# Transformer layer with self-attention, cross-attention and feed-forward, then second cross-attention

A Trainium2 kernel in raw Bass, and a series of changes to it. Each change is traced through the code, then its result is given.

The kernel handles 16 batches of 56 tokens in a row of `nc.Block()` sections, each holding one instruction list per engine. Self-attention runs over eight tiles of two batches, with buffers doubled by `slot`: the scalar engine stages `Qp` and `Xd`, GpSimd lays `Kbd` and `Vbd`, the tensor engine multiplies into PSUM, and the vector engine drains the scores and values. Cross-attention runs per batch over 12 chunks of 125 context rows; the scalar engine writes exponentials into the `NPB` slots of `Pb`, and `values` consumes them on the tensor engine. The context is split into fp16 high and low halves that are stored in `c_halves` and reloaded for the second cross-attention. Inside a block, counting semaphores order the engines, while the end of a block separates its compute from the next block's, as `stage(0, 0)` relies on when it reads `SQT` without a wait.

## The inputs

The reference program's inputs, by name, type and shape:

~~~text
x: float32 [16, 56, 128]
ctx_768: float32 [16, 1500, 96]
L0_xattn_w_qkv: float32 [128, 384]
L0_xattn_b_qkv: float32 [384]
L0_xattn_w_so: float32 [128, 128]
L0_xattn_b_so: float32 [128]
L0_xattn_w_q: float32 [128, 128]
L0_xattn_b_q: float32 [128]
L0_xattn_w_k: float32 [96, 128]
L0_xattn_b_k: float32 [128]
L0_xattn_w_v: float32 [96, 128]
L0_xattn_b_v: float32 [128]
L0_xattn_w_co: float32 [128, 128]
L0_xattn_b_co: float32 [128]
L0_xattn_w1: float32 [128, 512]
L0_xattn_b1: float32 [512]
L0_xattn_w2: float32 [512, 512]
L0_xattn_b2: float32 [512]
L0_xattn_w3: float32 [512, 128]
L0_xattn_b3: float32 [128]
L0_xattn_ln_g: float32 [128]
L0_xattn_ln_b: float32 [128]
L1_xattn_Wq: float32 [128, 1024]
L1_xattn_Wk: float32 [96, 1024]
L1_xattn_Wv: float32 [96, 1024]
L1_xattn_Wo: float32 [1024, 128]
L1_xattn_bo: float32 [128]
L1_xattn_gamma: float32 [128]
L1_xattn_beta: float32 [128]
~~~

## The kernel

This version passes the check below. Parts that the changes do not touch are left out, as marked.

~~~python
from contextlib import ExitStack
import numpy as np
import concourse.bass as bass
from concourse import mybir
from concourse.alu_op_type import AluOpType as ALU
ACT = mybir.ActivationFunctionType
AX = mybir.AxisListType
F32 = mybir.dt.float32
F16 = mybir.dt.float16
BF16 = mybir.dt.bfloat16
B, SQ, D = 16, 56, 128
SK, DC = 1500, 96
H = 16
DH0, DH1 = 8, 64
FF = 512
EPS = 1e-5
TOK = B * SQ
TP = 2 * SQ
NT = B // 2
HALF = TOK // 2
NQ = H * SQ
KC = 125
NC = SK // KC
SP = 500
NSP = SK // SP
G = 4
GH = H // G
PAIRS = H // 2
SCALE0 = DH0 ** -0.5
SCALE1 = DH1 ** -0.5
QT = NQ // 128
MR = 2 * QT
ON = 100
WS = 64.0
LIFT = 10 * float(np.log(2.0))
TWO_ONES = float(np.array(0x3C003C00, np.uint32).view(np.float32))
# ... lines 37 to 47 left out
def wait_for(eng, sem, count):
    if isinstance(count, int) and count <= 0:
        return
    eng.wait_ge(sem, count)
def spread(ap, dim, n):
    shape = list(ap.shape)
    return ap.unsqueeze(dim).broadcast_to(shape[:dim] + [n] + shape[dim:])
def over_pairs(eng, body, before=(), last=1):
# ... lines 56 to 62 left out
    for i in range(NT - last, NT):
        body(i, 0)
        body(i, 1)
def inside(i, par, ahead):
    return not isinstance(i, int) or 0 <= 2 * i + par + ahead < B
def program(nc, table, x, ctx_768, w_qkv, b_qkv, w_so, b_so, w_q, b_q, w_k, b_k, w_v, b_v, w_co, b_co,
            w1, b1, w2, b2, w3, b3, ln_g, ln_b, Wq, Wk, Wv, Wo, bo, gamma, beta, out):
    with ExitStack() as ctx:
        def sb_in(stack, name, shape, dt=F32):
            return stack.enter_context(nc.sbuf_tensor(name, shape, dt))
        def sb(name, shape, dt=F32):
            return sb_in(ctx, name, shape, dt)
        def sem(name):
            return ctx.enter_context(nc.semaphore(name))
        PS = ctx.enter_context(nc.psum_tensor("PS", [128, 8, 512], F32))
        tab = sb("tab", [128, C_END])
        ident = tab[:, C_ID:C_M4]
        X = sb("X", [TP, NT, D])
# ... lines 81 to 97 left out
        wq = sb("wq", [D, D])
        bq = sb("bq", [D, 1])
        wkv = sb("wkv", [DC + 1, 2, D])
        wkv16 = sb("wkv16", [DC + 1, 2, 2, D], F16)
        Qall = sb("Qall", [D, TOK], F16)
        Qrest = sb("Qrest", [D, TOK], F16)
        Q16 = sb("Q16", [96, G, TOK], F16)
        Wqk = sb("Wqk", [D, H, DC])
        cross = ExitStack()
        NPB = 4
        LAG0 = 2
        TURN = 72
        cx = sb_in(cross, "cx", [KC, 2, NC, DC])
        cHi = sb_in(cross, "cHi", [DC + 1, 2, SK], F16)
        cLo = sb_in(cross, "cLo", [DC, 2, SK], F16)
        KH = sb_in(cross, "KH", [D, 2, 2, SK], F16)
        Kst = sb_in(cross, "Kst", [96 + MR, 2, G, SK], F16)
        Vst = sb_in(cross, "Vst", [KC, 2, NC, PAIRS, 32])
        m_part = sb_in(cross, "m_part", [128, QT, NSP])
# ... lines 117 to 125 left out
        c_halves = nc.dram_tensor("c_halves", (B, 2, DC, SK), F16, kind="Internal").ap()
        k_halves = nc.dram_tensor("k_halves", (2, D, 2, SK), F16, kind="Internal").ap()
# ... lines 128 to 137 left out
        T_BANK, K_BANK, V_BANK = (WB, WB2, WB), (WB2, WB, WB2), WB2
        V_AT = {7: 0, 9: 1, 12: 2}
        PIECES = [(t, part) for part in range(NSP) for t in range(QT)]
        NPC = len(PIECES)
        BESIDE = [range(min(2 * c, NPC), min(2 * c + 2, NPC)) for c in range(NC + LAG0)]
# ... lines 143 to 145 left out
        SQT = sb_in(first, "SQT", [D, B, SQ])
        SKT = sb_in(first, "SKT", [D, B, SQ])
# ... lines 148 to 156 left out
        PT = sb_in(selfa, "PT", [TP, PAIRS, 128])
# ... lines 158 to 164 left out
        SB = 6
        def load_context(sp, i, par, ahead):
            slot, pair, n = (par + ahead) % 2, i + (par + ahead) // 2, i * 2 + par + ahead
            wait_for(sp, ct_turned, (n - 1) * 3)
            sp.dma_start(cx[:, slot], ctx_768[n].rearrange("(p c) d -> p c d", c=NC)).then_inc(cx_in[slot], 16)
        def store_context(sp, i, par, ahead):
            slot, n = (par + ahead) % 2, i * 2 + par + ahead
            sp.wait_ge(ct_split, n * 3 + 3)
            at = bass.ds(n, 1)
            sp.dma_start(c_halves[at, 0].rearrange("b p k -> p b k"), cHi[0:DC, slot:slot + 1, :]).then_inc(c_out, 16)
            sp.dma_start(c_halves[at, 1].rearrange("b p k -> p b k"), cLo[:, slot:slot + 1, :]).then_inc(c_out, 16)
        def lay_keys(sp, i, par, ahead):
            slot, n = (par + ahead) % 2, i * 2 + par + ahead
            def lay(part):
# ... lines 179 to 189 left out
        LOOP, BESIDE_Q, OPEN = range(3)
        def work_bank(banks, k, mode):
            if mode == OPEN:
                return 4 + k
            return (4, 5, 2)[k] if mode == BESIDE_Q else banks[k]
        def turn_context(pe, i, par, k, mode=LOOP):
            slot, pair, n = par, i + 1, i * 2 + par + 2
            if k == 0:
# ... lines 198 to 242 left out
        def keep_context(act, i, par, k, mode=LOOP):
            n, bank = i * 2 + par + 2, work_bank(T_BANK, k, mode)
            act.wait_ge(ct_turned, n * 3 + k + 1)
            if k == 0:
                wait_for(act, c_out, (n - 1) * 32)
            nc.scalar.copy(cHi[0:DC, par, k * SP:(k + 1) * SP], PS[0:DC, bank, 0:SP]).then_inc(ct_kept, 1)
# ... lines 249 to 253 left out
        def keep_keys(act, i, par, k, mode=LOOP):
# ... lines 255 to 258 left out
            nc.scalar.activation(KH[:, par, 0, k * SP:(k + 1) * SP], PS[:, bank, 0:SP], ACT.Identity, scale=1 / WS).then_inc(k_high, 1)
        def split_keys(dve, i, par, k, mode=LOOP):
            n, bank = i * 2 + par + 2, work_bank(K_BANK, k, mode)
            dve.wait_ge(k_high, n * 3 + k + 1)
            nc.vector.scalar_tensor_tensor(out=KH[:, par, 1, k * SP:(k + 1) * SP], in0=PS[:, bank, 0:SP], scalar=1 / WS,
                                           in1=KH[:, par, 0, k * SP:(k + 1) * SP], op0=ALU.mult, op1=ALU.subtract).then_inc(k_split, 1)
        def lay_queries(pool, i, par):
            nc.gpsimd.tensor_tensor(Qmx[:, par].rearrange("p (h q) -> p h q", h=H),
                                    Qall[:].rearrange("p (b q) -> p b q", b=B)[:, bass.ds(i * 2 + par + 2, 1), :].broadcast_to([D, H, SQ]),
                                    spread(tab[:, C_M16:C_MV], 2, SQ), ALU.mult).then_inc(qmx_laid, 1)
        def lay_own_keys(t, slot, j):
            nc.gpsimd.tensor_tensor(Kbd[:, slot, j], SKT[:, bass.ds(t * 2 + j, 1), :].broadcast_to([D, H // 2, SQ]),
                                    spread(tab[:, C_M8:C_END], 2, SQ), ALU.mult).then_inc(s_kbd, 1)
        table_in, x_in, qkv_in, bqk_in, bv_in, wkv_in, later_in = (
            sem("table_in"), sem("x_in"), sem("qkv_in"), sem("bqk_in"), sem("bv_in"), sem("wkv_in"), sem("later_in"))
# ... lines 274 to 276 left out
        with nc.Block() as block:
            @block.sync
            def _(sp):
                sp.dma_start(tab[:], table).then_inc(table_in, 16)
                sp.dma_start(X[:], x.rearrange("b q d -> (b q) d").rearrange("(t p) d -> p t d", p=TP)).then_inc(x_in, 16)
                sp.dma_start(wqkv[:], w_qkv).then_inc(qkv_in, 16)
                sp.dma_start(bqk[:], b_qkv[0:2 * D].rearrange("(s p) -> p s", p=D), allow_slow_non_contiguous=True).then_inc(bqk_in, 16)
                load_context(sp, -1, 0, 2)
                for which, (weight, bias) in enumerate(((w_k, b_k), (w_v, b_v))):
                    sp.dma_start(wkv[0:DC, which, :], weight).then_inc(wkv_in, 16)
                    sp.dma_start(wkv[DC:DC + 1, which, :], bias.unsqueeze(0)).then_inc(wkv_in, 16)
                sp.dma_start(rows[:, R_BV, :], b_qkv[2 * D:3 * D].partition_broadcast(TP)).then_inc(bv_in, 16)
                load_context(sp, -1, 0, 3)
            @block.gpsimd
            def _(pool):
                nc.gpsimd.memset(Vst[:, :, :, :, 16:32], 0.0).then_inc(v_zero, 1)
                pool.wait_ge(v_zero, 1)
                nc.gpsimd.memset(Vst[:, :, :, :, 16:17], 1.0).then_inc(ones_set, 1)
                pool.wait_ge(ones_set, 1)
                nc.gpsimd.memset(Kst[96:96 + MR].bitcast(F32), TWO_ONES).then_inc(ones_set, 1)
                pool.wait_ge(ones_set, 2)
                pool.wait_ge(qk_kept, 1)
                for j in range(2):
                    lay_own_keys(0, 0, j)
            @block.tensor
            def _(pe):
                pe.wait_ge(table_in, 16)
                pe.wait_ge(x_in, 16)
                for t in range(NT):
                    mm = pe.transpose(PS[:, t // 4, (t % 4) * TP:(t % 4 + 1) * TP], X[:, t, :], ident[0:TP, 0:TP])
                    if t % 4 == 3:
                        mm.then_inc(x_turned, 1)
                pe.wait_ge(qkv_in, 16)
                for half in range(2):
                    pe.wait_ge(x_kept, half + 1)
                    for s in (1, 0):
                        pe.matmul(PS[:, 2 * s + half, 0:HALF], wqkv[:, s * D:(s + 1) * D],
                                  T128[:, half * HALF:(half + 1) * HALF], start=True, stop=True).then_inc(qk_made, 1)
                    if half == 0:
                        for k in range(NSP):
                            turn_context(pe, -1, 0, k, mode=OPEN)
            @block.vector
            def _(dve):
                nc.vector.memset(Qp[:], 0.0).then_inc(qp_zero, 1)
                nc.vector.memset(cHi[DC:DC + 1].bitcast(F32), TWO_ONES).then_inc(ct_ones, 1)
                nc.vector.memset(Os[:, 4 * SQ:], 0.0).then_inc(zeros_set, 1)
                nc.vector.memset(an[:], 0.0).then_inc(zeros_set, 1)
                for half in range(2):
                    dve.wait_ge(x_turned, half + 1)
                    nc.vector.tensor_copy(T128[:, half * HALF:(half + 1) * HALF], PS[:, half, 0:HALF]).then_inc(x_kept, 1)
                for slot in range(2):
                    for j in range(2):
                        nc.vector.tensor_copy(Vbd[:, slot, j, :, 16:18], spread(tab[0:TP, C_MV:C_M8], 1, PAIRS)).then_inc(s_ones, 1)
                dve.wait_ge(bqk_in, 16)
                for half in range(2):
                    for at, (s, rows_of) in enumerate(((1, SKT), (0, SQT))):
                        dve.wait_ge(qk_made, 2 * half + at + 1)
                        nc.vector.tensor_scalar(rows_of[:, half * (B // 2):(half + 1) * (B // 2)].rearrange("p b q -> p (b q)"), PS[:, 2 * s + half, 0:HALF],
                                                bqk[:, s:s + 1], None, ALU.add).then_inc(qk_kept, 1)
                    if half == 0:
                        for k in range(NSP):
                            split_context(dve, -1, 0, k, mode=OPEN)
                dve.wait_ge(wkv_high, 1)
                nc.vector.scalar_tensor_tensor(out=wkv16[:, :, 1, :], in0=wkv[:], scalar=WS, in1=wkv16[:, :, 0, :],
                                               op0=ALU.mult, op1=ALU.subtract).then_inc(wkv_split, 1)
            @block.scalar
            def _(act):
                act.wait_ge(wkv_in, 64)
                nc.scalar.activation(wkv16[:, :, 0, :], wkv[:], ACT.Identity, scale=WS).then_inc(wkv_high, 1)
                for k in range(NSP):
                    keep_context(act, -1, 0, k, mode=OPEN)
        LATER = 19
        def row(k):
            return spread(rows[:, k, :], 1, NT)
        def over_tiles(eng, step):
            step(0, 0)
            step(1, 1)
            with eng.Fori(1, NT // 2 - 1) as i:
                step(i * 2, 0)
                step(i * 2 + 1, 1)
            for t in range(NT - 2, NT + 2):
                step(t, t % 2)
        def there(t, ahead):
            return not isinstance(t, int) or 0 <= t + ahead < NT
        with nc.Block() as block:
            @block.sync
            def _(sp):
                store_context(sp, -1, 0, 2)
                lay_keys(sp, -1, 0, 2)
                for k, row in ((R_SO, b_so), (R_CO, b_co), (R_B3, b3), (R_G, ln_g), (R_B, ln_b), (R_BO, bo)):
                    sp.dma_start(rows[:, k, :], row.partition_broadcast(TP)).then_inc(later_in, 16)
                for k, column in enumerate((ln_g, ln_b, gamma, beta)):
                    sp.dma_start(gains[:, k:k + 1], column.unsqueeze(1)).then_inc(later_in, 16)
                sp.dma_start(wso[:], w_so).then_inc(later_in, 16)
                sp.dma_start(wco[:], w_co).then_inc(later_in, 16)
                sp.dma_start(wq[:], w_q).then_inc(later_in, 16)
                sp.dma_start(bq[:], b_q.unsqueeze(1)).then_inc(later_in, 16)
                sp.dma_start(w1s[:], w1).then_inc(later_in, 16)
                sp.dma_start(w2s[:], w2.rearrange("(k p) n -> p k n", p=128)).then_inc(later_in, 16)
                sp.dma_start(w3s[:], w3.rearrange("(k p) n -> p k n", p=128)).then_inc(later_in, 16)
                sp.dma_start(b1s[:], b1.rearrange("(k p) -> p k", p=128), allow_slow_non_contiguous=True).then_inc(later_in, 16)
                sp.dma_start(b2s[:], b2.rearrange("(k p) -> p k", p=128), allow_slow_non_contiguous=True).then_inc(later_in, 16)
                sp.wait_ge(later_in, 16 * LATER)
            @block.gpsimd
            def _(pool):
                def step(t, slot):
                    if there(t, 0) and not (isinstance(t, int) and t == 0):
                        wait_for(pool, s_scores, t * 2 - 2)
                        for j in range(2):
                            lay_own_keys(t, slot, j)
                    if there(t, -1):
                        pool.wait_ge(s_vkept, t)
                        wait_for(pool, s_pv, t - 2)
                        for j in range(2):
                            v = nc.gpsimd.tensor_tensor(
                                Vbd[:, 1 - slot, j, :, 0:16].rearrange("p a (b c) -> p a b c", b=2),
                                V2[:, 1 - slot, j].rearrange("p (a b c) -> p a b c", a=PAIRS, b=2),
                                spread(spread(tab[0:TP, C_MV:C_M8], 1, PAIRS), 3, DH0), ALU.mult)
                        v.then_inc(s_vbd, 1)
                over_tiles(pool, step)
                pool.wait_ge(later_in, 16 * LATER)
                nc.gpsimd.tensor_tensor(X[:], X[:], row(R_SO), ALU.add).then_inc(s_biased, 1)
            @block.scalar
            def _(act):
                def stage(t, slot):
                    nc.scalar.copy(Qp[:, slot, :, 0:SQ], SQT[:, bass.ds(t * 2, 2), :]).then_inc(s_staged, 1)
                    nc.scalar.copy(Xd[:, slot], spread(T128[:].rearrange("p (b q) -> p b q", b=B)[:, bass.ds(t * 2, 2), :], 2, 2)).then_inc(s_staged, 1)
                def step(t, slot):
                    if there(t, -2):
                        act.wait_ge(s_aoT, t - 1)
                        nc.scalar.copy(att[:].rearrange("p (b q) -> p b q", b=B)[:, bass.ds(t * 2 - 4, 2), :],
                                       PS[:, SB, 256:384].rearrange("p (j q) -> p j q", j=2)[:, :, 0:SQ]).then_inc(s_att, 1)
                    if there(t, 1):
                        wait_for(act, s_v, t)
                        wait_for(act, s_scores, t * 2)
                        stage(t + 1, 1 - slot)
                    if there(t, -1):
                        for half in range(2):
                            act.wait_ge(s_turned, t * 2 - 1 + half)
                            nc.scalar.copy(PT[:, 4 * half:4 * half + 4].rearrange("p b c -> p (b c)"), PS[0:TP, 4 + half, :]).then_inc(s_pt, 1)
                    if isinstance(t, int) and t == 0:
                        for k in range(NSP):
                            keep_keys(act, -1, 0, k, mode=OPEN)
                    if there(t, 0):
                        act.wait_ge(s_sm, t + 1)
                        nc.scalar.activation(Pe[:, slot], Sm[:, slot], ACT.Exp, scale=SCALE0).then_inc(s_exp, 1)
                stage(0, 0)
                over_tiles(act, step)
            @block.tensor
            def _(pe):
                def own_values(t, slot):
                    pe.wait_ge(s_staged, t * 2 + 2)
                    wait_for(pe, s_vkept, t)
                    wait_for(pe, s_sm, t - 1)
                    pe.wait_ge(s_kbd, t * 2 + 2)
                    for j in range(2):
                        mm = pe.matmul(PS[0:TP, 7, j * D:(j + 1) * D], Xd[:, slot, j], wqkv[:, 2 * D:3 * D], start=True, stop=True)
                    mm.then_inc(s_v, 1)
                def first_keys():
                    pe.wait_ge(wkv_split, 1)
# ... lines 437 to 439 left out
                def step(t, slot):
                    other = 1 - slot
                    if there(t, 0):
                        for j in range(2):
                            for half in range(2):
                                rows_of = slice(64 * half, 64 * half + 64)
                                mm = pe.matmul(PS[64 * j:64 * j + 64, 2 * slot + half, 0:HALF], Qp[rows_of, slot, j, :],
                                               Kbd[rows_of, slot, j], start=True, stop=True)
                            mm.then_inc(s_scores, 1)
                    if isinstance(t, int) and t == 0:
                        first_keys()
                    if isinstance(t, int) and t == 1:
                        pe.wait_ge(k_split, NSP)
                    if there(t, -2):
                        pe.wait_ge(s_ao, t - 1)
                        pe.transpose(PS[:, SB, 256:384], ao[:].rearrange("p a b c -> p (a b c)"), ident).then_inc(s_aoT, 1)
                    if there(t, -1):
                        pe.wait_ge(s_exp, t)
                        wait_for(pe, s_pt, t * 2 - 2)
                        for p in range(PAIRS):
                            mm = pe.transpose(PS[0:TP, 4 + p // 4, (p % 4) * 128:(p % 4 + 1) * 128],
                                              Pe[:, other, p * TP:(p + 1) * TP], ident)
                            if p % 4 == 3:
                                mm.then_inc(s_turned, 1)
                    if there(t, 1):
                        own_values(t + 1, other)
                    if there(t, -1):
                        pe.wait_ge(s_vbd, t)
                        wait_for(pe, s_att, t - 1)
                        for p in range(PAIRS):
                            if p % 4 == 0:
                                pe.wait_ge(s_pt, t * 2 - 1 + p // 4)
                            for j in range(2):
                                mm = pe.matmul(PS[64 * j:64 * j + 64, SB, p * 18:(p + 1) * 18], PT[:, p, 64 * j:64 * j + 64],
                                               Vbd[:, other, j, p, :], start=True, stop=True)
                        mm.then_inc(s_pv, 1)
                own_values(0, 0)
                over_tiles(pe, step)
            @block.vector
            def _(dve):
                def step(t, slot):
                    if there(t, 0):
                        dve.wait_ge(s_v, t + 1)
                        if isinstance(t, int) and t == 0:
                            dve.wait_ge(bv_in, 16)
                        wait_for(dve, s_vbd, t - 1)
                        nc.vector.tensor_tensor(V2[:, slot], PS[0:TP, 7, 0:2 * D].rearrange("p (j d) -> p j d", j=2),
                                                spread(rows[:, R_BV, :], 1, 2), ALU.add).then_inc(s_vkept, 1)
                        dve.wait_ge(s_scores, t * 2 + 2)
                        sc = PS[:, 2 * slot:2 * slot + 2, 0:HALF].rearrange("p a (h k) -> p a h k", h=8)
                        nc.vector.tensor_reduce(top[:, slot].rearrange("p (a h) -> p a h", a=2), sc, AX.X, ALU.max).then_inc(s_top, 1)
                        dve.wait_ge(s_top, t + 1)
                        wait_for(dve, s_exp, t - 1)
                        nc.vector.tensor_tensor(Sm[:, slot].rearrange("p (a h k) -> p a h k", a=2, h=8), sc,
                                                spread(top[:, slot].rearrange("p (a h) -> p a h", a=2), 3, SQ),
                                                ALU.subtract).then_inc(s_sm, 1)
                    if isinstance(t, int) and t == 0:
                        for k in range(NSP):
                            split_keys(dve, -1, 0, k, mode=OPEN)
                    if there(t, -1):
                        dve.wait_ge(s_pv, t)
                        o = PS[:, SB, 0:PAIRS * 18].rearrange("p (a c) -> p a c", a=PAIRS)
                        nc.vector.reciprocal(rsum[:], o[:, :, 16:18]).then_inc(s_rsum, 1)
                        dve.wait_ge(s_rsum, t)
                        wait_for(dve, s_aoT, t - 1)
                        nc.vector.tensor_tensor(ao[:], o[:, :, 0:16].rearrange("p a (b c) -> p a b c", b=2),
                                                spread(rsum[:], 3, DH0), ALU.mult).then_inc(s_ao, 1)
                over_tiles(dve, step)
        selfa.close()
# ... lines 509 to 528 left out
        def add_and_sum(dve, link, tag, made):
            for half in range(2):
                dve.wait_ge(made, half + 1)
                tiles = range(4 * half, 4 * half + 4)
                at = slice(tiles[0], tiles[-1] + 1)
                nc.vector.tensor_tensor(work[:, at], PS[0:TP, half, :].rearrange("p (t d) -> p t d", d=D), X[:, at], ALU.add).then_inc(link, 1)
                dve.wait_ge(link, tag + 1)
                tag = sum_tiles(dve, link, tag + 1, work, tiles)
            return tag
        def norm_spread(dve, link, tag, var_ready, root_ready):
# ... lines 539 to 541 left out
            dve.wait_ge(link, tag + NT)
            nc.vector.tensor_scalar(spreads[:, 0, :].unsqueeze(2), mean_var[:, :, 1:2], EPS, None, ALU.add).then_inc(var_ready, 1)
            dve.wait_ge(root_ready, 1)
            nc.vector.reciprocal(spreads[:, 2, :], spreads[:, 1, :]).then_inc(link, 1)
# ... lines 546 to 554 left out
        def keep_turned_dve(dve, turned, kept, gain):
            dve.wait_ge(turned, 1)
            nc.vector.tensor_scalar(T128[:, 0:HALF], PS[:, 0, 0:HALF], gains[:, gain:gain + 1], gains[:, gain + 1:gain + 2],
                                    ALU.mult, ALU.add).then_inc(kept, 1)
        def keep_turned_act(act, turned, kept, gain):
            act.wait_ge(turned, 2)
            nc.scalar.activation(T128[:, HALF:TOK], PS[:, 1, 0:HALF], ACT.Identity, bias=gains[:, gain + 1:gain + 2],
                                 scale=gains[:, gain:gain + 1]).then_inc(kept, 1)
        def norm_to_residual(pool, step, bias):
            nc.gpsimd.tensor_tensor(X[:], normed[:], row(R_G), ALU.mult).then_inc(step, 1)
            pool.wait_ge(step, 1)
            nc.gpsimd.tensor_tensor(X[:], X[:], row(R_B), ALU.add).then_inc(step, 1)
            pool.wait_ge(step, 2)
            nc.gpsimd.tensor_tensor(X[:], X[:], row(bias), ALU.add).then_inc(step, 1)
        a_proj, a_link, a_var, a_root = sem("a_proj"), sem("a_link"), sem("a_var"), sem("a_root")
        a_normed, a_turned, a_kept, a_kept_act, a_all, a_high, a_low, q_in = (
            sem(n) for n in ("a_normed", "a_turned", "a_kept", "a_kept_act", "a_all", "a_high", "a_low", "q_in"))
        with nc.Block() as block:
            @block.sync
            def _(sp):
                sp.wait_ge(a_high, 1)
                for block_row in range(2):
                    for g in range(G):
                        sp.dma_start(Q16[32 * block_row:32 * block_row + 32, g, :], Qall[32 * g:32 * g + 32, :]).then_inc(q_in, 16)
                sp.wait_ge(a_low, 1)
                for g in range(G):
                    sp.dma_start(Q16[64:96, g, :], Qrest[32 * g:32 * g + 32, :]).then_inc(q_in, 16)
            @block.gpsimd
            def _(pool):
                pool.wait_ge(a_high, 1)
                lay_queries(pool, -1, 0)
            @block.tensor
            def _(pe):
                project_tiles(pe, att, wso[:], a_proj)
                for k in range(NSP):
                    v_piece(pe, -1, 1, k, early=True)
                turn_normed(pe, a_normed, a_turned)
                pe.wait_ge(a_kept, 1)
                pe.wait_ge(a_kept_act, 1)
                for half in range(2):
                    mm = pe.matmul(PS[:, 6 + half, 0:HALF], wq[:], T128[:, half * HALF:(half + 1) * HALF], start=True, stop=True)
                mm.then_inc(a_all, 1)
                for k in range(NSP):
                    turn_context(pe, -1, 1, k, mode=BESIDE_Q)
            @block.vector
            def _(dve):
                tag = add_and_sum(dve, a_link, 0, a_proj)
                norm_spread(dve, a_link, tag, a_var, a_root)
                norm_tiles(dve, work, a_normed)
                keep_turned_dve(dve, a_turned, a_kept, 0)
                dve.wait_ge(a_high, 1)
                nc.vector.scalar_tensor_tensor(out=Qrest[:].rearrange("p (h c) -> p h c", h=2), in0=PS[:, 6:8, 0:HALF], scalar=bq[:, 0:1],
                                               in1=Qall[:].rearrange("p (h c) -> p h c", h=2), op0=ALU.add, op1=ALU.subtract).then_inc(a_low, 1)
                for k in range(NSP):
                    split_context(dve, -1, 1, k, mode=BESIDE_Q)
            @block.scalar
            def _(act):
                for k in range(NSP):
                    keep_values(act, -1, 1, k)
                norm_root(act, a_var, a_root)
                keep_turned_act(act, a_turned, a_kept_act, 0)
                act.wait_ge(a_all, 1)
                nc.scalar.activation(Qall[:].rearrange("p (h c) -> p h c", h=2), PS[:, 6:8, 0:HALF], ACT.Identity, bias=bq[:, 0:1]).then_inc(a_high, 1)
                for k in range(NSP):
                    keep_context(act, -1, 1, k, mode=BESIDE_Q)
        with nc.Block() as block:
            @block.sync
            def _(sp):
                def body(i, par):
                    if inside(i, par, 3):
                        load_context(sp, i, par, 3)
                    if inside(i, par, 2):
                        store_context(sp, i, par, 2)
                        lay_keys(sp, i, par, 2)
                over_pairs(sp, body, before=((-1, 1),), last=2)
                sp.wait_ge(c_out, 32 * B)
            @block.gpsimd
            def _(pool):
                def body(i, par):
                    b = i * 2 + par
                    if inside(i, par, 1):
                        slot, n = (par + 1) % 2, b + 1
                        wait_for(pool, st_done, b * NC * 2)
                        if isinstance(i, int) and i < 0:
                            pool.wait_ge(q_in, 16 * 3 * G)
                        wait_for(pool, m_laid, b + 1)
                        for g in range(G):
                            q = nc.gpsimd.tensor_tensor(
                                Qst[0:96, slot, g].rearrange("p (j q) -> p j q", j=GH),
                                Q16[:, g, :].rearrange("p (b q) -> p b q", b=B)[:, bass.ds(n, 1), :].broadcast_to([96, GH, SQ]),
                                spread(tab[0:96, C_M4:C_MM], 2, SQ), ALU.mult)
                        q.then_inc(q_laid, 1)
                    if inside(i, par, 2):
                        wait_for(pool, s_filled, (b + 1) * NPC)
                        lay_queries(pool, i, par)
                over_pairs(pool, body, before=((-1, 1),))
                norm_to_residual(pool, x_steps, R_CO)
            @block.tensor
            def _(pe):
                def scores_t(i, par, c):
                    n = i * 2 + par
                    if c == 0:
                        for part in range(NSP):
                            pe.wait_ge(kst_in[part], n * 48 + 48)
                        pe.wait_ge(q_laid, n + 1)
                        pe.wait_ge(m_laid, n + 1)
                    for half in range(2):
                        u = 2 * c + half
# ... lines 663 to 666 left out
                        mm.then_inc(st_done, 1)
                def values(i, par, c):
                    n = i * 2 + par
                    pe.wait_ge(exp_done, (n * NC + c) * 2 + 2)
                    if c == 0:
                        pe.wait_ge(v_kept, n * 3 + 3)
                        wait_for(pe, o_kept, n)
                    for p in range(PAIRS):
                        mm = pe.matmul(PS[32 * (p % 4):32 * (p % 4) + 32, OB, (p // 4) * TP:(p // 4 + 1) * TP],
                                       Vst[:, par, c, p, :], Pb[:, c % NPB, p * TP:(p + 1) * TP],
                                       start=(c == 0 and p < 4), stop=(c == NC - 1), skip_group_check=True)
                    mm.then_inc(pv_done, 1)
# ... lines 679 to 702 left out
                def body(i, par):
                    b = i * 2 + par
                    has_b, has_1, has_2, has_old = inside(i, par, 0), inside(i, par, 1), inside(i, par, 2), inside(i, par, -1)
                    at_start = not has_b
                    for c in range(NC + LAG0):
                        pieces = list(BESIDE[c]) if has_1 else []
                        if has_b and c < NC:
                            scores_t(i, par, c)
                        for k in pieces[:1]:
                            score_piece(i, par, k)
                        if has_b and c % 2 == 1 and c >= LAG0 + 1:
                            values(i, par, c - LAG0 - 1)
                            values(i, par, c - LAG0)
                        if has_2 and not at_start and c < 3:
                            turn_context(pe, i, par, c)
                        if has_2 and 3 <= c < 6:
                            k_piece(pe, i, par, c - 3)
                        if has_b and has_old and c == 6:
                            turn_output(b - 1, b * 3 + 8 if has_2 else None)
                        if has_1 and not at_start and c in V_AT:
                            v_piece(pe, i, par, V_AT[c])
                        if has_b and has_old and c == 8:
# ... lines 725 to 733 left out
            def _(act):
# ... lines 735 to 741 left out
                def body(i, par):
# ... lines 743 to 747 left out
                    for c in range(NC + LAG0):
                        for half in range(2) if has_b and c < NC else ():
                            u = 2 * c + half
                            act.wait_ge(st_done, b * 2 * NC + u + 1)
                            if half == 0:
                                wait_for(act, pv_done, b * NC + c - NPB + 1)
                            nc.scalar.activation(Pb[:, c % NPB, half * HALF:(half + 1) * HALF], PS[0:KC, u % 3, 0:HALF],
                                                 ACT.Exp, scale=SCALE0).then_inc(exp_done, 1)
# ... lines 756 to 767 left out
            def _(dve):
# ... lines 769 to 785 left out
                def body(i, par):
# ... lines 787 to 801 left out
                    if has_1:
# ... lines 803 to 812 left out
                        nc.vector.tensor_tensor(Qst[96:96 + MR, slot].rearrange("p g c -> p (g c)").rearrange("p (t q) -> p t q", t=QT),
                                                spread(PS[96:96 + MR, MB, 0:128], 1, QT),
                                                spread(tab[96:96 + MR, C_MM:C_M16], 2, 128), ALU.mult).then_inc(m_laid, 1)
                over_pairs(dve, body, before=((-1, 1),))
                normalise(B - 1)
# ... lines 818 to 820 left out
        QK = late.enter_context(nc.sbuf_tensor("QK", [DC, 2, B, H, SQ], F16))
# ... lines 822 to 824 left out
        cTl = sb_in(late, "cTl", [DC, 2, SK], F16)
        Qh = sb_in(late, "Qh", [DC + MR, 2, NQ], F16)
        Ql = sb_in(late, "Ql", [DC, 2, NQ], F16)
        m21 = sb_in(late, "m21", [128, QT, NSP])
        n_ones, n_cx = sem("n_ones"), [sem("n_cx0"), sem("n_cx1")]
        n_in = [[sem("n_high0"), sem("n_high1")], [sem("n_low0"), sem("n_low1")]]
        n_st, n_fill, n_red, n_mlink = sem("n_st"), sem("n_fill"), sem("n_red"), sem("n_mlink")
        O1, W1, S1 = 4, 6, (3, 7)
        PIECES1 = [(t, part) for part in range(NSP) for t in range(QT)]
        def load_halves(sp, i, par, half, queries_made=None, ahead=False):
            slot, n = (par + 1) % 2, i * 2 + par + 1
            keys, queries = ((cTh, Qh), (cTl, Ql))[half]
            if half == 0 and not ahead:
                wait_for(sp, n_st, (n - 1) * 2 * NC)
            at = bass.ds(n, 1)
            sp.dma_start(keys[0:DC, slot:slot + 1, :], c_halves[at, half].rearrange("b p k -> p b k")).then_inc(n_in[half][slot], 16)
            if queries_made is not None:
                sp.wait_ge(queries_made, H)
            sp.dma_start(queries[0:DC, slot].rearrange("p (h q) -> p h q", h=H).unsqueeze(1), QK[:, half, at]).then_inc(n_in[half][slot], 16)
        def score_piece1(pe, i, par, k):
            slot, n = (par + 1) % 2, i * 2 + par + 1
            t, part = PIECES1[k]
# ... lines 847 to 881 left out
        QK_BANKS = (0, 1, 2, 4, 5, 6)
        def pieces_beside(n):
            return range(min(2 * max(n - H - 4, 0), NPC), min(2 * max(n - H - 3, 0), NPC))
        with nc.Block() as block:
            @block.sync
            def _(sp):
                sp.dma_start(Wqs[:], Wq).then_inc(wq1_in, 16)
                sp.dma_start(Wks[:], Wk).then_inc(wk1_in, 16)
                sp.dma_start(Wvs[:], Wv).then_inc(wv1_in, 16)
                sp.dma_start(Wos[:], Wo.rearrange("(t p) d -> p t d", p=128)).then_inc(wo1_in, 16)
                sp.dma_start(d_cx[:, 0], ctx_768[0].rearrange("(p c) d -> p c d", c=NC)).then_inc(n_cx[0], 16)
                load_halves(sp, -1, 1, 0, g_high)
                load_halves(sp, -1, 1, 1, g_low)
                load_halves(sp, 0, 0, 0, ahead=True)
                load_halves(sp, 0, 0, 1, ahead=True)
            @block.gpsimd
            def _(pool):
                nc.gpsimd.memset(cTh[96:96 + MR].bitcast(F32), TWO_ONES).then_inc(n_ones, 1)
                pool.wait_ge(n_ones, 1)
                nc.gpsimd.memset(cNh[:, :, :, DC:DC + 1], 1.0).then_inc(n_ones, 1)
                pool.wait_ge(n_ones, 2)
                pool.wait_ge(c_normed, NT)
                norm_to_residual(pool, c_x, R_B3)
                pool.wait_ge(c_x, 3)
                pool.wait_ge(wvo_kept, 2)
                nc.gpsimd.tensor_tensor(Wvo16[:, 1], Wvo, Wvo16[:, 0], ALU.subtract).then_inc(wvo_split, 1)
            @block.tensor
            def _(pe):
# ... lines 910 to 1001 left out
            def _(dve):
# ... lines 1003 to 1012 left out
                for t in range(NT):
                    dve.wait_ge(d_link, tag + t + 1)
                    nc.vector.scalar_tensor_tensor(out=X[:, t, :], in0=work[:, t, :], scalar=spreads[:, 2, t:t + 1], in1=rows[:, R_B, :],
                                                   op0=ALU.mult, op1=ALU.add).then_inc(d_link, 1)
                dve.wait_ge(d_link, tag + 2 * NT)
                tag = sum_tiles(dve, e_link, 0, X, range(NT))
# ... lines 1019 to 1030 left out
        NP = 4
        LAG = 2
# ... lines 1033 to 1042 left out
        Y = sb_in(late, "Y", [TP, D])
        Z = sb_in(late, "Z", [TP, D])
# ... lines 1045 to 1052 left out
        DV = sum(low_on_dve)
# ... lines 1054 to 1060 left out
                    (slice(cut + 1, H), slice(0, SQ), src[:, SQ - rest:NQ - 512].rearrange("p (h q) -> p h q", q=SQ)))
        with nc.Block() as block:
            @block.sync
            def _(sp):
                def load_context(i, par):
                    slot, n = par, i * 2 + par + 2
                    wait_for(sp, n_st, (n - 2) * 2 * NC + 2 * (LAG + 2))
                    sp.dma_start(d_cx[:, slot], ctx_768[n].rearrange("(p c) d -> p c d", c=NC)).then_inc(n_cx[slot], 16)
                def body(i, par):
                    if inside(i, par, 0) and inside(i, par, 1) and not (isinstance(i, int) and i == 0 and par == 0):
                        load_halves(sp, i, par, 0)
                        load_halves(sp, i, par, 1)
                    if inside(i, par, 2):
                        load_context(i, par)
                    if par == 0 and not (isinstance(i, int) and i <= 0):
                        store(i - 1)
                def store(t):
                    sp.wait_ge(n_z, t + 1)
                    sp.dma_start(out_tiles[t], Z[:]).then_inc(n_out, 16)
                over_pairs(sp, body, before=((-1, 1),))
                store(NT - 1)
                sp.wait_ge(n_out, 16 * NT)
            @block.gpsimd
            def _(pool):
                def body(i, par):
                    b = i * 2 + par
                    for c in range(NC):
                        if inside(i, par, 0) and not low_on_dve[c]:
                            pool.wait_ge(n_exp, (b * NC + c) * 2 + 2)
                            high = P1[:, c % NP].bitcast(BF16)[:, 1::2]
                            nc.gpsimd.tensor_tensor(Pl[:, c % NP], P1[:, c % NP], high, ALU.subtract).then_inc(n_low_p, 1)
                        if inside(i, par, 1) and c == 4:
                            slot, n = (par + 1) % 2, b + 1
                            pool.wait_ge(n_cn, n + 1)
                            nc.gpsimd.tensor_tensor(cNl[:, slot], d_cx[:, slot], cNh[:, slot, :, 0:DC], ALU.subtract).then_inc(n_cnl, 1)
                over_pairs(pool, body, before=((-1, 1),))
            @block.tensor
            def _(pe):
                def scores_t(i, par, c, half):
# ... lines 1100 to 1107 left out
                    pe.matmul(o, cTh[0:DC, par, at], Ql[:, par, cols], start=False, stop=False)
                    pe.matmul(o, cTl[:, par, at], Qh[0:DC, par, cols], start=False, stop=True).then_inc(n_st, 1)
                def values(i, par, c, tiles):
                    n = i * 2 + par
                    if tiles[0] == 0:
                        if low_on_dve[c]:
                            pe.wait_ge(n_low_d, n * DV + sum(low_on_dve[:c + 1]))
                        else:
                            pe.wait_ge(n_low_p, n * (NC - DV) + c + 1 - sum(low_on_dve[:c + 1]))
                        if c == 0:
                            pe.wait_ge(n_cnl, n + 1)
                            wait_for(pe, n_on, n)
                    for t in tiles:
                        o = PS[:, O1 + t // 4, (t % 4) * ON:(t % 4) * ON + DC + 1]
                        cols = slice(t * 128, (t + 1) * 128)
                        high = P1[:, c % NP].bitcast(BF16)[:, 1::2][:, cols]
                        pe.matmul(o, high, cNh[:, par, c, :], start=(c == 0 and t % 4 == 0), stop=False, skip_group_check=True)
                        pe.matmul(o[:, 0:DC], high, cNl[:, par, c, :], start=False, stop=False, skip_group_check=True)
                        mm = pe.matmul(o, Pl[:, c % NP, cols], cNh[:, par, c, :], start=False, stop=(c == NC - 1), skip_group_check=True)
                    if tiles[-1] == QT - 1:
                        mm.then_inc(n_pv, 1)
# ... lines 1129 to 1283 left out
_INS = ['x', 'ctx_768', 'L0_xattn_w_qkv', 'L0_xattn_b_qkv', 'L0_xattn_w_so', 'L0_xattn_b_so', 'L0_xattn_w_q',
# ... lines 1285 to 1288 left out
def kernel(**inputs):
# ... lines 1290 to 1293 left out
    args = [nc.dram_tensor("shape_table", arrays["shape_table"].shape, F32, kind="ExternalInput").ap()]
    for name in _INS:
        a = np.ascontiguousarray(inputs[name])
        arrays[f"in_{name}"] = a
        args.append(nc.dram_tensor(f"in_{name}", a.shape, mybir.dt.from_np(a.dtype), kind="ExternalInput").ap())
    args.append(nc.dram_tensor("out_0", (B, SQ, D), F32, kind="ExternalOutput").ap())
# ... lines 1300 to 1303 left out
~~~

## The check

Each version is built for the chip and then run in the instruction-level simulator with its race detector on. The run must end, and the outputs must be finite and agree with the reference within bounds. A version can fail by a data race (a PSUM bank conflict among them), a semaphore race, a deadlock, NaN or inf, wrong values, a read of memory that it has not written, or a refusal by the build. The simulator fills memory that was never written with NaN and refuses most reads of bytes that still belong to an earlier tile.

## Change 1, to the kernel above

~~~diff
--- before.py
+++ after.py
@@ -346,6 +346,10 @@
                 for k in range(NSP):
                     keep_context(act, -1, 0, k, mode=OPEN)
         LATER = 19
+        tt_in = sem("tt_in")
+        TS = sb_in(selfa, "TS", [128, 1536], F16)
+        TT = sb_in(selfa, "TT", [128, 12, 128], F16)
+        tz = sem("tz")
         def row(k):
             return spread(rows[:, k, :], 1, NT)
         def over_tiles(eng, step):
@@ -377,8 +381,12 @@
                 sp.dma_start(b1s[:], b1.rearrange("(k p) -> p k", p=128), allow_slow_non_contiguous=True).then_inc(later_in, 16)
                 sp.dma_start(b2s[:], b2.rearrange("(k p) -> p k", p=128), allow_slow_non_contiguous=True).then_inc(later_in, 16)
                 sp.wait_ge(later_in, 16 * LATER)
+                sp.wait_ge(tz, 1)
+                sp.dma_start_transpose(TT[:], TS[:]).then_inc(tt_in, 16)
+                sp.wait_ge(tt_in, 16)
             @block.gpsimd
             def _(pool):
+                nc.gpsimd.memset(TS[:], 0.5).then_inc(tz, 1)
                 def step(t, slot):
                     if there(t, 0) and not (isinstance(t, int) and t == 0):
                         wait_for(pool, s_scores, t * 2 - 2)
@@ -831,10 +839,10 @@
         n_st, n_fill, n_red, n_mlink = sem("n_st"), sem("n_fill"), sem("n_red"), sem("n_mlink")
         O1, W1, S1 = 4, 6, (3, 7)
         PIECES1 = [(t, part) for part in range(NSP) for t in range(QT)]
-        def load_halves(sp, i, par, half, queries_made=None, ahead=False):
+        def load_halves(sp, i, par, half, queries_made=None):
             slot, n = (par + 1) % 2, i * 2 + par + 1
             keys, queries = ((cTh, Qh), (cTl, Ql))[half]
-            if half == 0 and not ahead:
+            if half == 0:
                 wait_for(sp, n_st, (n - 1) * 2 * NC)
             at = bass.ds(n, 1)
             sp.dma_start(keys[0:DC, slot:slot + 1, :], c_halves[at, half].rearrange("b p k -> p b k")).then_inc(n_in[half][slot], 16)
@@ -892,8 +900,6 @@
                 sp.dma_start(d_cx[:, 0], ctx_768[0].rearrange("(p c) d -> p c d", c=NC)).then_inc(n_cx[0], 16)
                 load_halves(sp, -1, 1, 0, g_high)
                 load_halves(sp, -1, 1, 1, g_low)
-                load_halves(sp, 0, 0, 0, ahead=True)
-                load_halves(sp, 0, 0, 1, ahead=True)
             @block.gpsimd
             def _(pool):
                 nc.gpsimd.memset(cTh[96:96 + MR].bitcast(F32), TWO_ONES).then_inc(n_ones, 1)
@@ -1067,7 +1073,7 @@
                     wait_for(sp, n_st, (n - 2) * 2 * NC + 2 * (LAG + 2))
                     sp.dma_start(d_cx[:, slot], ctx_768[n].rearrange("(p c) d -> p c d", c=NC)).then_inc(n_cx[slot], 16)
                 def body(i, par):
-                    if inside(i, par, 0) and inside(i, par, 1) and not (isinstance(i, int) and i == 0 and par == 0):
+                    if inside(i, par, 0) and inside(i, par, 1):
                         load_halves(sp, i, par, 0)
                         load_halves(sp, i, par, 1)
                     if inside(i, par, 2):
~~~

The change adds a memset of `TS` and a transposing DMA into `TT` behind a `tz` wait, and moves the second batch's `load_halves` calls from the earlier block into the last block's `body`. Two things are to be checked: whether `tz` and `tt_in` order every access to `TS` and `TT`, and whether each `n_in` semaphore still receives every increment its readers wait for.

The GpSimd memset writes all of `TS` and raises `tz` to 1; `sp.wait_ge(tz, 1)` stands before the transpose, so the only read of `TS` follows its only write. The DMA alone writes `TT`, and `sp.wait_ge(tt_in, 16)` asks for its full count, so the data has landed before sync leaves the block and before `selfa.close()`.

Each `load_halves` call puts two DMAs, 32 counts, on `n_in[half][slot]`. The deleted calls and the deleted guard both name i = 0, par = 0, where `slot` is 1 and `n` is 1. `body(0, 0)` in the last block now makes those two calls, so `n_in[0][1]` and `n_in[1][1]` still receive 32 each for batch 1.

Nothing holds them back: the count `(n - 1) * 2 * NC` is 0, and the preceding `load_context(-1, 1)` has −24 + 8 = −16, so `wait_for` returns in both. `QK` is complete for batches 0 to 7, batch 1 among them, because sync waited for `g_high` and `g_low` to reach `H` in the block before. The next load into slot 1, batch 3, waits for `n_st` of 48, which covers the scores of batches 0 and 1.

Verdict: it passes the check.

Result: the version passed the check.

## Change 2, to the kernel above

~~~diff
--- before.py
+++ after.py
@@ -104,7 +104,8 @@
         Q16 = sb("Q16", [96, G, TOK], F16)
         Wqk = sb("Wqk", [D, H, DC])
         cross = ExitStack()
-        NPB = 4
+        NPB = 8
+        GV = 4
         LAG0 = 2
         TURN = 72
         cx = sb_in(cross, "cx", [KC, 2, NC, DC])
@@ -493,9 +494,12 @@
                         nc.vector.tensor_tensor(Sm[:, slot].rearrange("p (a h k) -> p a h k", a=2, h=8), sc,
                                                 spread(top[:, slot].rearrange("p (a h) -> p a h", a=2), 3, SQ),
                                                 ALU.subtract).then_inc(s_sm, 1)
-                    if isinstance(t, int) and t == 0:
-                        for k in range(NSP):
-                            split_keys(dve, -1, 0, k, mode=OPEN)
+                        dve.wait_ge(s_v, t + 1)
+                        if isinstance(t, int) and t == 0:
+                            dve.wait_ge(bv_in, 16)
+                        wait_for(dve, s_vbd, t - 1)
+                        nc.vector.tensor_tensor(V2[:, slot], PS[0:TP, 7, 0:2 * D].rearrange("p (j d) -> p j d", j=2),
+                                                spread(rows[:, R_BV, :], 1, 2), ALU.add).then_inc(s_vkept, 1)
                     if there(t, -1):
                         dve.wait_ge(s_pv, t)
                         o = PS[:, SB, 0:PAIRS * 18].rearrange("p (a c) -> p a c", a=PAIRS)
@@ -637,7 +641,6 @@
                         wait_for(pool, st_done, b * NC * 2)
                         if isinstance(i, int) and i < 0:
                             pool.wait_ge(q_in, 16 * 3 * G)
-                        wait_for(pool, m_laid, b + 1)
                         for g in range(G):
                             q = nc.gpsimd.tensor_tensor(
                                 Qst[0:96, slot, g].rearrange("p (j q) -> p j q", j=GH),
@@ -710,8 +713,7 @@
                             scores_t(i, par, c)
                         for k in pieces[:1]:
                             score_piece(i, par, k)
-                        if has_b and c % 2 == 1 and c >= LAG0 + 1:
-                            values(i, par, c - LAG0 - 1)
+                        if has_b and c >= LAG0:
                             values(i, par, c - LAG0)
                         if has_2 and not at_start and c < 3:
                             turn_context(pe, i, par, c)
~~~

The change sets `NPB` to 8, issues `values` once per step, adds a `V2` addition after the score subtraction in place of the `split_keys` calls, and drops the GpSimd wait on `m_laid`. Two things are to be checked: whether `k_split` still reaches the `NSP` that the tensor engine waits for, and whether each `Pb` slot is read by `values` before it is overwritten.

`NSP` is 3, and the three deleted `split_keys` calls at t = 0 each raised `k_split` by one. `pe.wait_ge(k_split, NSP)` remains in `step(1, 1)`, where the tensor engine would stall. For `Pb`, step c issues `values` for chunk c − 2, and the scalar engine waits for `pv_done` of 12b + c − 7, which covers chunk c − 8 from c = 8 on, before it writes slot c % 8. Below that the slot's last readers are the previous batch's `values`, which stand before the scores that its `st_done` wait covers. The slots hold.

A third place is met before that stall. The added `V2` lines follow the subtraction, yet no hunk touches the copy at the head of `if there(t, 0):`, so each tile adds twice. At t = 0 the first copy raises `s_vkept` to 1. That is the only vector count `own_values(1, 1)`, the last work of the tensor engine's `step(0, 0)`, needs before writing bank 7. The second copy reads `PS[0:TP, 7, 0:2 * D]` behind `s_v` ≥ 1, already met by tile 0's product.

Write and read of bank 7 are unordered, and the Trainium skill's page "PSUM — Partial Sum Buffer" calls such overlap in one bank and quadrant a hardware error.

Verdict: it fails with a data race.

Result: the version failed with a data race.

~~~text
PsumBankConflict: PSUM bank conflict (core 0): DVE READ(PS) and the earlier PE WRITE(PS) both use PSUM bank 7, partitions 0-31, and nothing orders them: the earlier instruction is PE instruction #41 and engine DVE is only synchronized with PE instructions through #30. Two engines may not access one 2048-byte PSUM bank within the same 32-partition quadrant at the same time, reads included and whether or not their bytes overlap (here partitions 0-111 on PE and 0-111 on DVE): the bank is one single-ported RAM per partition and the hardware does not arbitrate. On trn2 the NEFF runs to completion and NRT reports TRAINIUM_NC_ERROR_TYPE_PSUM_COLLISION (NRT_EXEC_COMPLETED_WITH_ERR, code 1004), a colliding read can return corrupted data and a colliding Activation or DVE write is mostly dropped; measured for every pairing of a PE write, an Activation read or write and a DVE read or write in one block, clean across quadrants and across banks. Order the two with a semaphore wait, or put them on different banks. (neuron-cc's scheduler fences such pairs, in a pass concourse does not run; Tile serializes the accesses to each PSUM bank.)
[cut]
~~~

## Change 3, to the kernel above

~~~diff
--- before.py
+++ after.py
@@ -461,8 +461,11 @@
                                               Pe[:, other, p * TP:(p + 1) * TP], ident)
                             if p % 4 == 3:
                                 mm.then_inc(s_turned, 1)
-                    if there(t, 1):
-                        own_values(t + 1, other)
+                    if there(t, 0):
+                        wait_for(pe, s_vkept, t)
+                        for j in range(2):
+                            mm = pe.matmul(PS[0:TP, 7, j * D:(j + 1) * D], Xd[:, slot, j], wqkv[:, 2 * D:3 * D], start=True, stop=True)
+                        mm.then_inc(s_v, 1)
                     if there(t, -1):
                         pe.wait_ge(s_vbd, t)
                         wait_for(pe, s_att, t - 1)
@@ -473,18 +476,11 @@
                                 mm = pe.matmul(PS[64 * j:64 * j + 64, SB, p * 18:(p + 1) * 18], PT[:, p, 64 * j:64 * j + 64],
                                                Vbd[:, other, j, p, :], start=True, stop=True)
                         mm.then_inc(s_pv, 1)
-                own_values(0, 0)
                 over_tiles(pe, step)
             @block.vector
             def _(dve):
                 def step(t, slot):
                     if there(t, 0):
-                        dve.wait_ge(s_v, t + 1)
-                        if isinstance(t, int) and t == 0:
-                            dve.wait_ge(bv_in, 16)
-                        wait_for(dve, s_vbd, t - 1)
-                        nc.vector.tensor_tensor(V2[:, slot], PS[0:TP, 7, 0:2 * D].rearrange("p (j d) -> p j d", j=2),
-                                                spread(rows[:, R_BV, :], 1, 2), ALU.add).then_inc(s_vkept, 1)
                         dve.wait_ge(s_scores, t * 2 + 2)
                         sc = PS[:, 2 * slot:2 * slot + 2, 0:HALF].rearrange("p a (h k) -> p a h k", h=8)
                         nc.vector.tensor_reduce(top[:, slot].rearrange("p (a h) -> p a h", a=2), sc, AX.X, ALU.max).then_inc(s_top, 1)
~~~

The change replaces the `own_values` calls with inline matmuls for the current tile inside the tensor engine's `step`, and removes the vector engine's `s_v` wait and its addition into `V2`. Two things are to be checked: whether some instruction still writes `V2` and raises `s_vkept` to every count waited for, and whether the tensor engine reads `Qp`, `Kbd` and `Xd` only after they are written.

The deleted vector lines held the `tensor_tensor` into `V2[:, slot]` that raised `s_vkept`; the rest of that engine's `step` writes `top`, `Sm`, `KH`, `rsum` and `ao`. Still waiting are `wait_for(pe, s_vkept, t)` and `pool.wait_ge(s_vkept, t)`. The first returns at t = 0, but at t = 1 both want 1 while the semaphore stays at 0. That is a stall in `step(1, 1)`, with `V2` left unwritten.

An earlier fault lies at tile 0. `Kbd` for that tile comes from the block before. `Qp` and `Xd` are copied by `stage(0, 0)`, which opens the scalar engine's list with no wait and raises `s_staged` to 2. The tensor engine's `pe.wait_ge(s_staged, t * 2 + 2)` sits inside `own_values`, and both calls to it are gone.

The tensor engine's list therefore starts with four score matmuls of `step(0, 0)` reading `Qp[rows_of, slot, j, :]`, slot 0, while the scalar engine writes `Qp[:, slot, :, 0:SQ]` in the same slot. Nothing orders the two, so this race precedes the stall; the inline reads of `Xd[:, 0]` are equally unordered.

Verdict: it fails with a data race.

Result: the version failed with a data race.

~~~text
RaceCondition: Single-core race (core 0)
WRITE(Qp) without proper synchronization with prior op READ(Qp) which is PE instruction #25, but this WRITE is only synchronized with PE instructions through #24.
Prior Instruction I-428 :  PE Matmult out=[dt.float32@PS_set:[[4096, 64], [1, 448]]] in=[dt.float32@Kbd_set:[[1792, 64], [1, 448]], dt.float32@Qp_set:[[256, 64], [1, 64]]] start_tensor_calc=True stop_tensor_calc=True tile_size=(64, 64) tile_position=(0, 0) 
Current Instruction I-295 : ACT TensorCopy out=[dt.float32@Qp_set:[[256, 128], [64, 2], [1, 56]]] in=[dt.float32@SQT_set:[[896, 128], [1, 112]]]  update:S[s_staged]++1
~~~
